# Moving the turned-query and turned-output PSUM evacuations from VectorE to ScalarE, with a uniform slot schedule for queries and output transposes

A Trainium2 kernel in raw Bass, reviewed for correctness before it was run.

## The reference

~~~python
import numpy as np
import jax
import jax.numpy as jnp
def _softmax(x, axis=-1):
    return jax.nn.softmax(x, axis=axis)
def _gelu(x):
    return jax.nn.gelu(x, approximate=True)
def _silu(x):
    return jax.nn.silu(x)
def _sigmoid(x):
    return jax.nn.sigmoid(x)
def _layernorm(x, axis=-1, eps=1e-05):
    m = jnp.mean(x, axis=axis, keepdims=True)
    v = jnp.var(x, axis=axis, keepdims=True)
    return (x - m) / jnp.sqrt(v + eps)
def _scatter_add(tgt, idx, src, axis=0):
    return tgt.at[idx].add(src)
def _segment_sum(src, seg, n):
    return jax.ops.segment_sum(src, seg, n)
kernel_name = 'mk_flamingo_gated_d1_seqx_r4_c88f54'
def setup_inputs(seed: int=0):
    np.random.seed(seed)
    _w = jnp.asarray
    def _rec_inputs():
        import jax
        import jax.numpy as jnp
        _rk = jax.random.key(seed)
        x = -0.0005207 + 1.001 * jax.random.normal(jax.random.fold_in(_rk, 1), (32, 112, 256), jnp.float32)
        _lenS = 112 - jax.random.randint(jax.random.fold_in(_rk, 7), (32,), 0, max(1, 112 // 4) + 1, jnp.int32)
        _lenS2 = 375 - jax.random.randint(jax.random.fold_in(_rk, 8), (32,), 0, max(1, 375 // 4) + 1, jnp.int32)
        _ctx_1024P = jax.random.normal(jax.random.fold_in(_rk, 11), (32, 16, 256), jnp.float32)
        _ctx_1024c = jax.random.dirichlet(jax.random.fold_in(_rk, 511), 0.3 * jnp.ones((16,), jnp.float32), (32, 375))
        _ctx_1024t = jnp.einsum('bsk,bkd->bsd', _ctx_1024c, _ctx_1024P)
        _ctx_1024t = _ctx_1024t * jax.lax.rsqrt(jnp.mean(jnp.square(_ctx_1024t)) + 1e-12) * 0.953939
        ctx_1024 = -0.000514642 + 1.00011 * (_ctx_1024t + 0.3 * jax.random.normal(jax.random.fold_in(_rk, 611), (32, 375, 256), jnp.float32))
        _g = jax.random.normal(jax.random.fold_in(_rk, 9001), (2, 1), jnp.float32)
        _g = jnp.sign(_g) * jnp.maximum(jnp.abs(_g), 1.0) + (_g == 0) * 1.0
        g_xattn = _g[0]
        g_ffn = _g[1]
        return (x, ctx_1024, g_xattn, g_ffn)
    x, ctx_1024, g_xattn, g_ffn = _rec_inputs()
    def _L0_xattn_setup():
        import jax, jax.numpy as jnp
        import numpy as np
        import math
        B, S, D, H = (1, 512, 256, 16)
        DK = D // H
        DH = 64
        LOG_T_MIN = math.log(0.1)
        LOG_T_MAX = math.log(10.0)
        def _linear(x, W, b):
            return x @ W.T + b
        key = jax.random.key(seed)
        ks = jax.random.split(key, 20)
        p = 0.02
        return {'query': jax.random.normal(ks[0], (B, S, D), jnp.float32), 'key': jax.random.normal(ks[1], (B, S, D), jnp.float32), 'value': jax.random.normal(ks[2], (B, S, D), jnp.float32), 'Wq': jax.random.normal(ks[3], (D, D), jnp.float32) * p, 'bq': jax.random.normal(ks[4], (D,), jnp.float32) * p, 'Wk': jax.random.normal(ks[5], (D, D), jnp.float32) * p, 'bk': jax.random.normal(ks[6], (D,), jnp.float32) * p, 'Wv': jax.random.normal(ks[7], (D, D), jnp.float32) * p, 'bv': jax.random.normal(ks[8], (D,), jnp.float32) * p, 'Wo': jax.random.normal(ks[9], (D, D), jnp.float32) * p, 'bo': jax.random.normal(ks[10], (D,), jnp.float32) * p, 'w1': jax.random.normal(ks[11], (DH, 3), jnp.float32) * 0.3, 'b1': jax.random.normal(ks[12], (DH,), jnp.float32) * 0.1, 'w2': jax.random.normal(ks[13], (DH, DH), jnp.float32) * 0.1, 'b2': jax.random.normal(ks[14], (DH,), jnp.float32) * 0.1, 'w3': jax.random.normal(ks[15], (1, DH), jnp.float32) * 0.1, 'b3': jnp.full((1,), (LOG_T_MIN + LOG_T_MAX) / 2, jnp.float32)}
    _L0_xattn_all = _L0_xattn_setup()
    _L0_xattn_in = {k: v for k, v in _L0_xattn_all.items() if k in ('Wq', 'bq', 'Wk', 'bk', 'Wv', 'bv', 'Wo', 'bo', 'w1', 'b1', 'w2', 'b2', 'w3', 'b3')}
    del _L0_xattn_all
    def _L0_ffn_setup():
        import jax, jax.numpy as jnp
        import numpy as np
        HIDDEN = 256
        INNER = 1024
        def _weight_quant(w):
            scale = 1.0 / jnp.clip(jnp.mean(jnp.abs(w)), 1e-05)
            wq = jnp.clip(jnp.round(w * scale), -1.0, 1.0) / scale
            return w + jax.lax.stop_gradient(wq - w)
        def _act_quant(x):
            scale = 127.0 / jnp.clip(jnp.max(jnp.abs(x), axis=-1, keepdims=True), 1e-05)
            xq = jnp.clip(jnp.round(x * scale), -128.0, 127.0) / scale
            return x + jax.lax.stop_gradient(xq - x)
        def _bitlinear(x, w):
            return jnp.einsum('bsi,oi->bso', _act_quant(x), _weight_quant(w))
        key = jax.random.key(seed)
        k0, k1, k2, k3 = jax.random.split(key, 4)
        x = jax.random.normal(k0, (4, 512, HIDDEN), dtype=jnp.float32)
        w_gate = jax.random.normal(k1, (INNER, HIDDEN), dtype=jnp.float32) / np.sqrt(HIDDEN)
        w_up = jax.random.normal(k2, (INNER, HIDDEN), dtype=jnp.float32) / np.sqrt(HIDDEN)
        w_down = jax.random.normal(k3, (HIDDEN, INNER), dtype=jnp.float32) / np.sqrt(INNER)
        return {'x': x, 'w_gate': w_gate, 'w_up': w_up, 'w_down': w_down}
    _L0_ffn_all = _L0_ffn_setup()
    _L0_ffn_in = {k: v for k, v in _L0_ffn_all.items() if k in ('w_gate', 'w_up', 'w_down')}
    del _L0_ffn_all
    return {'x': x, 'ctx_1024': ctx_1024, 'g_xattn': g_xattn, 'g_ffn': g_ffn, 'L0_xattn_Wq': _L0_xattn_in['Wq'], 'L0_xattn_bq': _L0_xattn_in['bq'], 'L0_xattn_Wk': _L0_xattn_in['Wk'], 'L0_xattn_bk': _L0_xattn_in['bk'], 'L0_xattn_Wv': _L0_xattn_in['Wv'], 'L0_xattn_bv': _L0_xattn_in['bv'], 'L0_xattn_Wo': _L0_xattn_in['Wo'], 'L0_xattn_bo': _L0_xattn_in['bo'], 'L0_xattn_w1': _L0_xattn_in['w1'], 'L0_xattn_b1': _L0_xattn_in['b1'], 'L0_xattn_w2': _L0_xattn_in['w2'], 'L0_xattn_b2': _L0_xattn_in['b2'], 'L0_xattn_w3': _L0_xattn_in['w3'], 'L0_xattn_b3': _L0_xattn_in['b3'], 'L0_ffn_w_gate': _L0_ffn_in['w_gate'], 'L0_ffn_w_up': _L0_ffn_in['w_up'], 'L0_ffn_w_down': _L0_ffn_in['w_down']}
def reference(x, ctx_1024, g_xattn, g_ffn, L0_xattn_Wq, L0_xattn_bq, L0_xattn_Wk, L0_xattn_bk, L0_xattn_Wv, L0_xattn_bv, L0_xattn_Wo, L0_xattn_bo, L0_xattn_w1, L0_xattn_b1, L0_xattn_w2, L0_xattn_b2, L0_xattn_w3, L0_xattn_b3, L0_ffn_w_gate, L0_ffn_w_up, L0_ffn_w_down):
    import jax
    import jax.numpy as jnp
    def _L0_xattn_ref(query, key, value, Wq, bq, Wk, bk, Wv, bv, Wo, bo, w1, b1, w2, b2, w3, b3):
        import jax, jax.numpy as jnp
        import numpy as np
        import math
        B, S, D, H = (1, 512, 256, 16)
        DK = D // H
        DH = 64
        LOG_T_MIN = math.log(0.1)
        LOG_T_MAX = math.log(10.0)
        def _linear(x, W, b):
            return x @ W.T + b
        b, sq, d = query.shape
        sk = key.shape[1]
        h, dk = (H, DK)
        Q = _linear(query, Wq, bq).reshape(b, sq, h, dk).transpose(0, 2, 1, 3)
        K = _linear(key, Wk, bk).reshape(b, sk, h, dk).transpose(0, 2, 1, 3)
        V = _linear(value, Wv, bv).reshape(b, sk, h, dk).transpose(0, 2, 1, 3)
        qk = jnp.einsum('bhqd,bhkd->bhqk', Q, K)
        scores = qk / math.sqrt(dk)
        mean_sim = scores.mean(axis=(-2, -1))
        max_sim = scores.max(axis=-1).mean(axis=-1)
        probs = jax.nn.softmax(scores, axis=-1)
        entropy_proxy = jnp.var(probs, axis=-1, ddof=1).mean(axis=-1)
        feats = jnp.stack([mean_sim, max_sim, entropy_proxy], axis=-1)
        hidden = jax.nn.gelu(_linear(feats, w1, b1), approximate=False)
        hidden = jax.nn.gelu(_linear(hidden, w2, b2), approximate=False)
        log_t = jnp.clip(_linear(hidden, w3, b3), LOG_T_MIN, LOG_T_MAX)
        t = jnp.exp(log_t)[..., None]
        attn_scores = qk / (2.0 * t)
        attn = jax.nn.softmax(attn_scores, axis=-1)
        attn = jnp.nan_to_num(attn, nan=0.0)
        out = jnp.einsum('bhqk,bhkd->bhqd', attn, V)
        out = out.transpose(0, 2, 1, 3).reshape(b, sq, d)
        return _linear(out, Wo, bo)
    def _L0_ffn_ref(x, w_gate, w_up, w_down):
        import jax, jax.numpy as jnp
        import numpy as np
        HIDDEN = 256
        INNER = 1024
        def _weight_quant(w):
            scale = 1.0 / jnp.clip(jnp.mean(jnp.abs(w)), 1e-05)
            wq = jnp.clip(jnp.round(w * scale), -1.0, 1.0) / scale
            return w + jax.lax.stop_gradient(wq - w)
        def _act_quant(x):
            scale = 127.0 / jnp.clip(jnp.max(jnp.abs(x), axis=-1, keepdims=True), 1e-05)
            xq = jnp.clip(jnp.round(x * scale), -128.0, 127.0) / scale
            return x + jax.lax.stop_gradient(xq - x)
        def _bitlinear(x, w):
            return jnp.einsum('bsi,oi->bso', _act_quant(x), _weight_quant(w))
        gate = jax.nn.silu(_bitlinear(x, w_gate))
        up = _bitlinear(x, w_up)
        return _bitlinear(gate * up, w_down)
    x = x + jnp.tanh(g_xattn[0]) * _L0_xattn_ref(_layernorm(x, axis=-1), ctx_1024, ctx_1024, L0_xattn_Wq, L0_xattn_bq, L0_xattn_Wk, L0_xattn_bk, L0_xattn_Wv, L0_xattn_bv, L0_xattn_Wo, L0_xattn_bo, L0_xattn_w1, L0_xattn_b1, L0_xattn_w2, L0_xattn_b2, L0_xattn_w3, L0_xattn_b3)
    x = x + jnp.tanh(g_ffn[0]) * _L0_ffn_ref(_layernorm(x, axis=-1), L0_ffn_w_gate, L0_ffn_w_up, L0_ffn_w_down)
    return x
_drawn_inputs = setup_inputs
def setup_inputs(seed=0):
    import zlib
    import numpy as np
    out = dict(_drawn_inputs(seed))
    spreads = {}
    factors = {'L0_xattn_Wq': 8.0,
     'L0_xattn_bq': 8.0,
     'L0_xattn_Wk': 8.0,
     'L0_xattn_bk': 8.0,
     'L0_xattn_bv': 8.0,
     'L0_xattn_bo': 3.462,
     'L0_xattn_w1': 8.0,
     'L0_xattn_b1': 8.0,
     'L0_xattn_w2': 8.0,
     'L0_xattn_b2': 8.0,
     'L0_xattn_w3': 8.0}
    for name, (base, spread) in spreads.items():
        noise = np.random.default_rng([zlib.crc32(name.encode()), seed]).standard_normal(out[name].shape)
        drawn = base * np.exp(spread * noise) if base else spread * noise
        out[name] = jnp.asarray(drawn.astype(out[name].dtype))
    for name, factor in factors.items():
        out[name] = (out[name] * factor).astype(out[name].dtype)
    return out
~~~

## The kernel before

This version passed the check below.

Parts that the change does not touch are left out, as marked.

~~~python
import math
from contextlib import ExitStack
import concourse.bass as bass
from concourse import mybir
F32 = mybir.dt.float32
BF16 = mybir.dt.bfloat16
ALU = mybir.AluOpType
ACT = mybir.ActivationFunctionType
AX = mybir.AxisListType
B, SQ, SK, D = 32, 112, 375, 256
H, DK = 16, 16
P = 128
C = D // P
HG = P // DK
KC = 3
KR = P
KEYS = [min(KR, SK - c * KR) for c in range(KC)]
SKP = KC * KR
VW = 32
F = 1024
FC = F // P
DH = 64
LOG_T_MIN, LOG_T_MAX = math.log(0.1), math.log(10.0)
EPS = 1e-5
ROUND = 1.5 * 2.0 ** 23
FLT_MAX = 3.4028234663852886e38
TWO_ONES = 1.0 + 0x3F80 / 2.0 ** 23
PARTS = 3
K_STACK = [0, 1, 2, 0, 1, 0]
STACK = len(K_STACK) * DK
MROW = STACK
SLOTS = 8
RING = 4
KRING = 6
CRING = 6
VRING = 3
SRING = 8
K_AHEAD = 2
Q_AHEAD = 2
V_LAG = 2
BACK = 26
O_LAG = 4
P_LAG = 5
LN_GROUPS = [(0, 1), (1, 4), (4, 10)]
HOMED = 4
LN2 = math.log(2.0)
TILES = B * SQ // P
GROUP = 2
EARLY_TILES = 22
EARLY_GROUPS = EARLY_TILES // GROUP
TAILED = EARLY_GROUPS + 1
HRING, XRING, X_LAG, T_LAG, Y_LAG, YRING = 4, 8, 2, 3, 6, 4
HHRING = 4
ON_DVE = 7
XSC_MIN = 1e-5 * math.sqrt(EPS)
GROUPS = TILES // GROUP
TAIL = SLOTS * B + 2
def gated_block(nc, x_d, ctx_d, cst, out_d):
    qbounce = nc.dram_tensor("qbounce", (KRING, PARTS, DK * H, SQ), BF16).ap()
    x2_d = nc.dram_tensor("x2_dram", (B, SQ, D), F32).ap()
# ... lines 61 to 63 left out
    with es:
        def sb(name, shape, dt=F32):
            return es.enter_context(nc.sbuf_tensor(name, shape, dt))
        def ps(name, shape, dt=F32):
            return es.enter_context(nc.psum_tensor(name, shape, dt))
        def sem(name):
            return es.enter_context(nc.semaphore(name))
# ... lines 71 to 81 left out
        ctxt = sb("ctxt", [P, CRING, C, SK])
        xn, xnt = sb("xn", [SQ, D]), sb("xnt", [P, C, SQ])
        kp, qp = sb("kp", [P, 2, C, PARTS, SK], BF16), sb("qp", [P, 2, PARTS, C, SQ], BF16)
        kf, qf = sb("kf", [P, C, SK]), sb("qf", [P, C, SQ])
# ... lines 86 to 103 left out
        rl, on, onn, ong = sb("rl", [SQ, H]), sb("on", [SQ, D]), sb("onn", [SQ, D]), sb("ong", [SQ, D])
        ot = sb("ot", [P, C, SQ])
        xa, xm, x2 = sb("xa", [SQ, 2, D]), sb("xm", [SQ, 2, D]), sb("x2", [SQ, 2, D])
        xt = sb("xt", [P, 2, D])
        LN_REST = LN_GROUPS[-1][1]
        PAIRS = (B - LN_REST) // 2
# ... lines 110 to 113 left out
        FW = D * F // P
# ... lines 115 to 141 left out
        hq, hqt = roomy(HRING, F, True), roomy(HRING, F, True)
        ty, yo, xr = roomy(2, D), roomy(YRING, D), roomy(XRING, D)
        def in_half(h):
            return slice(h * FW // 2, (h + 1) * FW // 2)
        def halves(n):
            return [slice(0, F // 2), slice(F // 2, F)] if n == TILES - 1 else [slice(0, F)]
        def step_of(n):
            return n // GROUP if n < TILES - GROUP else n - (TILES - GROUP) // GROUP
        def in_step(j):
            return [n for n in range(TILES) if step_of(n) == j]
        def need(k):
            return (P * k + P - 1) // SQ
        def xqt(k):
            slot = k % (GROUP * TAILED)
            home, at = (in_kp, slot) if slot < 17 else (in_kf, slot - 17) if slot < EARLY_TILES else (in_ctx, slot - EARLY_TILES)
            return home[:, at * D:(at + 1) * D].rearrange("p (c r) -> p c r", c=C)
        p_s = [ps(f"p_s{i}", [P, 2, 512]) for i in range(2)]
        p_t = [ps(f"p_t{i}", [P, 512]) for i in range(2)]
        p_o = ps("p_o", [P, 512])
        p_m = ps("p_m", [P, 512])
        RIDE, RIDE_H, RIDE_G = SK, H // 4 * SQ, H // 4 * SQ + 2 * H
        ride = [p_s[i][:, :, RIDE:RIDE + SQ] for i in range(2)]
        o_acc = p_o[:, 0:H // 4 * SQ].rearrange("p (g q) -> p g q", q=SQ)
        t_m = p_o.ap().bitcast(BF16)[0:PARTS * H, 2 * RIDE_H:2 * RIDE_H + SQ]
        t_h1 = p_o[0:DH, RIDE_H:RIDE_H + 2 * H]
        t_h2 = p_o[0:DH, RIDE_G:RIDE_G + 2 * H]
        t_h3 = p_o[:, RIDE_H:RIDE_H + 2 * H]
        OT_AT = 2
        V_AT = {6: (0, V_LAG), 7: (1, V_LAG), 0: (2, V_LAG + 1)}
        V_COPY_AT = {7: (0, V_LAG), 0: (1, V_LAG + 1), 1: (2, V_LAG + 1)}
        last_ride = p_t[1][:, 0:C * SQ].rearrange("p (c q) -> p c q", c=C)
        tail_ride = p_s[0][:, 1, 0:C * SQ].rearrange("p (c q) -> p c q", c=C)
        zero = p_t[0][:, 511:512]
        p_g, p_u = p_s[0], p_s[1]
        p_y = [p_o, p_m]
        def st_home(r, i):
            return p_s[1][:, i, :] if r + BACK >= TAIL and r % 2 == 1 else p_t[i][:, :]
        def ride_of(t, m5):
            return last_ride if m5 == B - 1 else tail_ride if t >= TAIL else ride[t % 2]
        def p_xq(i):
            home = p_s[0].ap().bitcast(BF16).rearrange("p b k -> p (b k)") if i < EARLY_GROUPS else p_t[1].ap().bitcast(BF16)
            return home[:, 0:GROUP * D].rearrange("p (g c r) -> p g c r", g=GROUP, c=C)
        s_wk, s_wq, s_w = sem("s_k_weights"), sem("s_q_weights"), sem("s_weights")
        s_bk, s_k = sem("s_k_bias"), sem("s_ident")
        s_xs = [sem(f"s_x_rows{i}") for i in range(len(LN_GROUPS))]
        s_xp = [sem(f"s_x_pairs{i}") for i in range(len(passing))]
        s_pbn, s_pag = sem("s_pairs_bn"), sem("s_pairs_aggr")
        s_kd = sem("s_k0_split_chain")
        s_ones = sem("s_ones_rows")
        s_xa, s_xm = [sem(f"s_xa{i}") for i in range(2)], [sem(f"s_xm{i}") for i in range(2)]
        s_x2d = [sem(f"s_x2_in_dram{i}") for i in range(2)]
        s_ctx = [sem(f"s_ctx{i}") for i in range(CRING)]
        s_pre, s_ln, s_lnq = sem("s_setup_dve"), sem("s_ln_dve"), sem("s_ln_sqrt")
        s_prp, s_pra = sem("s_setup_pool"), sem("s_setup_act")
        s_xn, s_xt, s_xtc = sem("s_xn"), sem("s_xt"), sem("s_xt_copied")
        s_kmm, s_kc, s_kx, s_kp2 = (sem(f"s_k_{i}") for i in ("projected", "copied", "split_chain", "split"))
        s_qmm, s_qc, s_qs, s_qx, s_qp2 = (sem(f"s_q_{i}") for i in ("projected", "copied", "summed", "split_chain", "split"))
        s_vmm, s_vc = sem("s_v_projected"), sem("s_v_copied")
        s_kst = [sem(f"s_kstack{i}") for i in range(KRING)]
# ... lines 201 to 207 left out
        s_ob, s_rl, s_on, s_onx, s_ong = (sem(f"s_o_{i}") for i in ("back", "recip", "normed", "guard_chain", "guarded"))
        s_ott, s_otc, s_op, s_xb, s_x2 = sem("s_ot"), sem("s_ot_copied"), sem("s_o_projected"), sem("s_xb"), sem("s_x2")
        s_wl = [sem(f"s_f_weights{i}") for i in range(3)]
        s_gfl, s_abs, s_tot, s_tn, s_scl, s_fw = (sem(f"s_f_{i}") for i in (
# ... lines 212 to 225 left out
        WEIGHTS = 11
        PRP_ONES, PRP_ROWS, PRP_LN2, PRP_VA = 1, 3, 4, 4 + VRING
        WQ, IDB, TGBO, W1B = 2, 3, 1, 4
        WRAW_AT, ABS_AT, TOT_AT, VA_AT = (6, 1, 3), ((13, 14), (9, 10), (11, 12)), 15, (20, 25, 26)
        SCALE_AT, UNCLIPPED_AT, CLIP_ROWS = ((17, 19), (16, 17), (20, 21)), ((25, 26), (18, 19), (24, 24)), 6
        PAIR_AT, PAIR_BN, PAIR_AGGR, ROWS_AT = 2, 10, 11, 9
        TN_TOT, TN_SCALE, TN_TGD = 2, 3, 4
        LN_DONE = 4 * len(LN_GROUPS)
        LN_VPE, LN_ALL = LN_DONE + 1, LN_DONE + 2
        LN_AT, LN_SQRT_AT, LN_RSTD_AT = (None, -16, -6), (None, -13, -4), (None, None, -4)
        FIRST_STACK, X2_AT = -10, -8
        REST_VAR, REST_SQRT, REST_RSTD = 6 * SLOTS + 6, 6 * SLOTS + 7, 7 * SLOTS + 1
        def ln_group(x):
            return next(i for i, (first, end) in enumerate(LN_GROUPS) if first <= x < end)
        def pair_at(t, lag):
            j, off = divmod(t - PAIR_AT - lag, 3)
            return j if off == 0 and 0 <= j < PAIRS else None
        def count(per_batch, n, extra=0):
            return per_batch * n + extra
        def ring_count(per_use, n, ring):
            return per_use * (n // ring + 1)
        ORDER = ["V2", "Q", "K0", "OP", "K1", "OB", "V0", "V1"]
        OF = {"Q": Q_AHEAD, "V0": -V_LAG, "V1": -V_LAG, "V2": -V_LAG - 1, "OP": -P_LAG, "K0": K_AHEAD, "K1": K_AHEAD, "OB": -O_LAG}
        FIRST, FIRST_KEYS = 2, {-16: (0, 0), -14: (0, 1), -12: (1, 0), -10: (1, 1)}
        def k_home(f, c):
            return p_t[c] if f < FIRST else p_m
        def active(piece, n):
            return 0 <= n + OF[piece] < B
        def emptied(piece, n):
            b = n + OF[piece]
            return {
                "Q": (s_qc, count(1, b, 1)),
                "V0": (s_vc, count(3, b, 1)), "V1": (s_vc, count(3, b, 2)), "V2": (s_vc, count(3, b, 3)),
                "K0": (s_kc, count(2, b, 1)), "K1": (s_kc, count(2, b, 2)),
                "OB": (s_on, count(1, b, 1)), "OP": (s_x2, count(1, b, 1)),
            }[piece]
        def before(piece, n):
            at = ORDER.index(piece)
            while n >= -K_AHEAD:
                at -= 1
                if at < 0:
                    n, at = n - 1, SLOTS - 1
                if n >= -K_AHEAD and active(ORDER[at], n) and not (ORDER[at] in ("K0", "K1") and n + K_AHEAD < FIRST):
                    return emptied(ORDER[at], n)
            return None
        def exps_done(t, i):
            return 2 * t + i + 1
        def pair_of(n):
            return n % 2 == 0 and 2 <= n <= B
        def roomy_row(n):
            return pair_of(n) and n < B
        def queries_at(n):
            return 0 if roomy_row(n - 1) else 1
        def turned(t):
            n, p = divmod(t, SLOTS)
            x = n + 1 + Q_AHEAD if p == 7 and pair_of(n) else n + Q_AHEAD if p == 0 and not pair_of(n - 1) else B
            return x if 0 <= x < B else None
        BETWEEN = {SLOTS * (B + 3) + 4: 0, SLOTS * (B + 3) + 6: 1, SLOTS * (B + 3) + 7: 2, SLOTS * (B + 4) + 1: 3, SLOTS * (B + 4) + 2: 4, SLOTS * (B + 4) + 5: 5, SLOTS * (B + 5) + 4: 6, SLOTS * (B + 6) + 4: 7}
        X_AT, SQ_AT = TAIL, 9
        VAR_AT, SQRT_AT, RSTD_AT, RSTD_LATE = SLOTS * B + 6, SLOTS * B + 7, SLOTS * (B + 3) + 2, 18
        IDLE = {TILES: 2, TILES + 3: 1}
        LATE_AT = {10: TAILED, 13: TAILED + 1}
        def stat_slot(b):
            n = b + P_LAG + 2
            return SLOTS * n + 5 if n > B - 2 else SLOTS * (n + n % 2) + 7
        def stat_load_slot(b):
            return SLOTS * (b + P_LAG + 1) + 6 if b + P_LAG + 2 > B - 2 else SLOTS * (b + P_LAG + 2)
        def group_at(t, lag):
            i, odd = divmod(t - X_AT - lag, 2)
            return i if odd == 0 and 0 <= i < TAILED else None
        def timeline(slot, tile):
            for t in range(-SLOTS * K_AHEAD, SLOTS * (B + P_LAG + 1) + 7):
                slot(t)
                if t in BETWEEN:
                    tile(BETWEEN[t])
            for s in range(len(BETWEEN), TILES + Y_LAG + 3):
                tile(s)
        block = es.enter_context(nc.Block())
        @block.sync
        def _(sp):
            def load_ctx(b):
                sp.dma_start(ctxt[:, b % CRING], ctx_d[b].rearrange("(c p) k -> p c k", p=P)).then_inc(s_ctx[b % CRING], 16)
            def load_xa(b):
# ... lines 309 to 349 left out
            def slot(t):
# ... lines 351 to 365 left out
                if p == 5 and 0 <= n - 4 < B:
# ... lines 367 to 371 left out
                    sp.dma_start(xm[:, m % 2, :], x_d[m]).then_inc(s_xm[m % 2], 16)
                if p == 5 and 0 <= n - P_LAG < B:
                    m5 = n - P_LAG
                    sp.wait_ge(s_x2, count(1, m5, 1))
                    sp.dma_start(x2_d[m5], x2[:, m5 % 2, :]).then_inc(s_x2d[m5 % 2], 16)
                if t == FIRST_STACK:
                    stack_first()
# ... lines 379 to 390 left out
                j = pair_at(t, 0)
                if j is not None:
                    load_pair(j)
                if 1 <= t - ROWS_AT + 1 < KRING:
# ... lines 395 to 405 left out
                i = group_at(t, -3)
                if i is not None:
                    if i == 0:
                        sp.wait_ge(s_vmm, count(3, 27, 3))
# ... lines 410 to 436 left out
        def _(pool):
# ... lines 438 to 475 left out
            def slot(t):
                n, p = divmod(t, SLOTS)
                m, m5 = n - O_LAG, n - P_LAG
                if p == 0 and 0 <= n - 1 < B:
                    b = n - 1
# ... lines 481 to 490 left out
                    nc.gpsimd.tensor_tensor(nmp[:, 2], nmr[:, :], nmp[:, 1], ALU.subtract).then_inc(s_mp, 1)
                if p == 1 and pair_of(n - 1):
                    j = (n - 1) // 2
                    pool.wait_ge(s_lt, j)
# ... lines 495 to 499 left out
                if p == 1 and 0 <= m5 < B:
                    if m5 == 0:
                        pool.wait_ge(s_smallw, TGBO)
                    else:
                        pool.wait_ge(s_x2, count(1, m5))
                    pool.wait_ge(s_xm[m5 % 2], ring_count(16, m5, 2))
                    nc.gpsimd.tensor_tensor(xm[:, m5 % 2, :], xm[:, m5 % 2, :], bo[0:SQ, :], ALU.add).then_inc(s_xb, 1)
                if p == 3 and 0 < n + Q_AHEAD < B:
                    split_q(n + Q_AHEAD)
                if p == 2 and pair_of(n):
# ... lines 510 to 533 left out
                    nc.gpsimd.tensor_tensor(fc[:, :], fc[:, :], fe[:, :], ALU.add).then_inc(s_fx, 1)
                if p == 4 and pair_of(n):
                    j = n // 2
                    pool.wait_ge(s_fr, j)
# ... lines 538 to 541 left out
                if (p == 5 and n >= 0 or t == X2_AT) and 1 < n + 3 < B:
                    x = n + 3
                    pool.wait_ge(s_ln, LN_ALL if x >= LN_REST else 4 * ln_group(x) + 4)
                    pool.wait_ge(s_xt, count(1, x))
                    if x >= HOMED:
                        pool.wait_ge(s_xa[x % 2], ring_count(16, x - HOMED, 2))
# ... lines 548 to 550 left out
                if p == 7 and 0 <= m < B:
# ... lines 552 to 554 left out
                    if m > 0:
                        pool.wait_ge(s_ott, count(1, m))
                    pool.wait_ge(s_onx, count(2, m, 2))
                    nc.gpsimd.tensor_tensor(ong[:, :], onn[:, :], on[:, :], ALU.add).then_inc(s_ong, 1)
# ... lines 559 to 584 left out
                i = group_at(t, 2)
                if i is not None:
                    quant_group(i)
            def quant_group(i):
# ... lines 589 to 620 left out
        def _(dve):
# ... lines 622 to 626 left out
            def ln_stats(i):
# ... lines 628 to 634 left out
                chain(last, s_ln, count(4, i, 2))
                chain(nc.vector.tensor_scalar(vpe[0:SQ, first:end], mv[:, first:end, 1], EPS, None, ALU.add), s_ln, count(4, i, 3))
            def ln_rstd(i):
                first, end = LN_GROUPS[i]
# ... lines 639 to 643 left out
            dve.wait_ge(s_wq, 32)
            chain(nc.vector.tensor_scalar(wq[:, :, :], wq[:, :, :], 0.25, None, ALU.mult), s_pre, 1)
            chain(nc.vector.tensor_scalar(bq[:, :], bq[:, :], 0.25, None, ALU.mult), s_pre, WQ)
            def split_first_q():
                lo, mid, hi = (qp[:, 0, i] for i in range(PARTS))
# ... lines 649 to 661 left out
            def setup(t):
# ... lines 663 to 667 left out
                if t == -14:
                    split_first_q()
                    split_first_k()
                    ln_rstd(1)
                    dve.wait_ge(s_xt, 1)
                    nc.vector.tensor_scalar(xn[:, :], x_row(1), mv[:, 1, 0:1], rstd[:, 1:2], ALU.subtract, ALU.mult).then_inc(s_xn, 1)
                if t == -6:
                    dve.wait_ge(s_k, 16)
                    chain(nc.vector.tensor_copy(identb[:, :], ident[:, :]), s_pre, IDB)
                j = pair_at(t, PAIR_BN - PAIR_AT)
                if j is not None:
                    b = LN_REST + 2 * j
                    dve.wait_ge(s_xp[j % len(passing)], ring_count(16, j, len(passing)))
# ... lines 681 to 683 left out
                j = pair_at(t, PAIR_AGGR - PAIR_AT)
                if j is not None:
                    b = LN_REST + 2 * j
                    dve.wait_ge(s_pbn, count(1, j, 1))
# ... lines 688 to 690 left out
                if t == REST_VAR:
                    dve.wait_ge(s_pag, PAIRS)
                    nc.vector.tensor_scalar(vpe[0:SQ, LN_REST:B], mv[:, LN_REST:B, 1], EPS, None, ALU.add).then_inc(s_ln, 1)
                if t == REST_RSTD:
                    dve.wait_ge(s_lnq, len(LN_GROUPS) + 1)
                    nc.vector.reciprocal(rstd[:, LN_REST:B], sdev[0:SQ, LN_REST:B]).then_inc(s_ln, 1)
            def slot(t):
                n, p = divmod(t, SLOTS)
                m, m5 = n - O_LAG, n - P_LAG
                def copy_v(b, ch):
                    if ch == 0 and b < VRING:
# ... lines 702 to 707 left out
                if p in V_COPY_AT:
                    ch, lag = V_COPY_AT[p]
                    if roomy_row(n - 1) and p in (0, 1):
                        if p == 0:
                            copy_v(n - lag, 2)
                    elif 0 <= n - lag < B:
                        copy_v(n - lag, ch)
                if p == queries_at(n) + 1 and 0 <= n + Q_AHEAD < B:
                    b = n + Q_AHEAD
                    dve.wait_ge(s_qmm, count(1, b, 1))
                    if b > 0:
                        dve.wait_ge(s_qp2, count(1, b))
# ... lines 720 to 722 left out
                    nc.vector.tensor_reduce(sumq[:, b % SRING, :], qf[:, :, :], axis=AX.X, op=ALU.add).then_inc(s_qs, 1)
                if p == 4 and 0 <= m5 < B:
                    dve.wait_ge(s_op, count(1, m5, 1))
                    dve.wait_ge(s_xb, count(1, m5, 1))
                    if m5 >= 2:
                        dve.wait_ge(s_x2d[m5 % 2], ring_count(16, m5 - 2, 2))
                    nc.vector.scalar_tensor_tensor(out=x2[:, m5 % 2, :], in0=p_m[0:SQ, 0:D], scalar=tg[0:SQ, 0:1], in1=xm[:, m5 % 2, :],
                                                   op0=ALU.mult, op1=ALU.add).then_inc(s_x2, 1)
                if p == 6 and 0 <= m < B:
                    ob = p_m[0:SQ, 0:H * VW].rearrange("q (h v) -> q h v", v=VW)
                    dve.wait_ge(s_ob, count(1, m, 1))
                    nc.vector.reciprocal(rl[:, :], ob[:, :, DK]).then_inc(s_rl, 1)
                    dve.wait_ge(s_rl, count(1, m, 1))
                    if m > 0:
                        dve.wait_ge(s_ong, count(1, m))
                    nc.vector.tensor_tensor(on[:, :].rearrange("q (h d) -> q h d", d=DK), ob[:, :, 0:DK],
                                            rl[:, :].unsqueeze(2).to_broadcast([SQ, H, DK]), ALU.mult).then_inc(s_on, 1)
                if p == 4 and pair_of(n):
                    j = n // 2
                    dve.wait_ge(s_fx, 9 * (j - 1) + 3)
                    nc.vector.reciprocal(fa[:, :], fa[:, :]).then_inc(s_fr, 1)
                if 0 <= t - 2 < SLOTS * B:
                    nb, pb = divmod(t - 2, SLOTS)
                    for i in range(2):
                        dve.wait_ge(s_e1, exps_done(t - 2, i))
                        last = nc.vector.bn_stats(stats[:, nb % RING, 2 * pb + i], ex[0:SQ, 2 * (t % 2) + i, :])
                    last.then_inc(s_bn, 1)
                if 0 <= t < SLOTS * B:
                    dve.wait_ge(s_s, count(SLOTS, n, p + 1))
                if p == OT_AT and 0 <= m5 < B:
                    dve.wait_ge(s_ott, count(1, m5, 1))
                    if m5 > 0:
                        dve.wait_ge(s_op, count(1, m5))
                    nc.vector.tensor_copy(ot[:, :, :], ride_of(t, m5)).then_inc(s_otc, 1)
                x = turned(t)
                if x is not None:
                    dve.wait_ge(s_xt, count(1, x, 1))
                    if x > 0:
                        dve.wait_ge(s_qmm, count(1, x))
                    nc.vector.tensor_copy(xnt[:, :, :], ride[t % 2]).then_inc(s_xtc, 1)
                if 0 <= t < SLOTS * B:
                    nc.vector.tensor_reduce(nm[:, n % RING, 2 * p:2 * p + 2], p_s[t % 2][0:SQ, :, 0:SK], axis=AX.X, op=ALU.max,
                                            negate=True).then_inc(s_max, 1)
                now = [k for k in range(TILES) if t == stat_slot(need(k))]
                for k in now:
                    dve.wait_ge(s_xl2[k % 2], ring_count(16, k, 2))
                    nc.vector.bn_stats(st2[:, k, :], xt[:, k % 2, :]).then_inc(s_bn2, 1)
                if p == 7 and roomy_row(n):
                    copy_v(n - V_LAG, 1)
                for k in now:
                    dve.wait_ge(s_bn2, k + 1)
                    nc.vector.bn_aggr(mv2[:, k], st2[:, k]).then_inc(s_ag, 1)
                setup(t)
                if t == TOT_AT:
                    dve.wait_ge(s_tot, 1)
                    nc.vector.tensor_scalar(wtot[:, :], p_t[0][:, 0:3], 1.0 / (D * F), None, ALU.mult).then_inc(s_tn, 1)
                    dve.wait_ge(s_tn, 1)
                    nc.vector.tensor_scalar(wtot[:, :], wtot[:, :], 1e-5, None, ALU.max).then_inc(s_tn, 1)
                    dve.wait_ge(s_tn, TN_TOT)
                    nc.vector.reciprocal(wscale[:, :], wtot[:, :]).then_inc(s_tn, 1)
                    dve.wait_ge(s_pra, 2)
                    nc.vector.tensor_tensor(tgd[:, :], tgf[:, :], wtot[:, 2:3], ALU.mult).then_inc(s_tn, 1)
                i = group_at(t, 0)
                if i is not None:
                    x_group(i)
                i = group_at(t, 4)
                if i is not None:
                    copy_group(i)
                if t == VAR_AT:
# ... lines 792 to 794 left out
            def rows_var(first, end, j):
                dve.wait_ge(s_ag, end)
                nc.vector.tensor_scalar(vpe2[:, first:end], mv2[:, first:end, 1], EPS, None, ALU.add).then_inc(s_ln2, 1)
            def rows_scale(first, end, j):
                dve.wait_ge(s_sq2, j + 1)
# ... lines 800 to 803 left out
                dve.wait_ge(s_ln2, count(3, j, 3))
                nc.vector.tensor_scalar(gsc[:, first:end], rstd2[:, first:end], wtot[:, 0:1], None, ALU.mult).then_inc(s_gs, 1)
                nc.vector.tensor_scalar(usc[:, first:end], rstd2[:, first:end], wtot[:, 1:2], None, ALU.mult).then_inc(s_gs, 1)
            def x_group(i):
                of = slice(GROUP * i, GROUP * (i + 1))
# ... lines 809 to 818 left out
                for g in range(GROUP):
                    k = GROUP * i + g
                    if i < TAILED:
                        last = nc.vector.tensor_scalar(fxn[:, i % 2, g], xl[:, i % 2, g], mv2[:, k, 0:1], None, ALU.subtract)
                    else:
                        last = nc.vector.scalar_tensor_tensor(out=fxn[:, i % 2, g], in0=xl[:, i % 2, g], scalar=mv2[:, k, 0:1],
# ... lines 825 to 891 left out
        def _(act):
# ... lines 893 to 913 left out
            def slot(t):
# ... lines 915 to 950 left out
                copying = p in (3, 5) and 0 <= f < B
                if copying and not 0 < t < BACK:
                    copy_k()
                for i in range(1, len(LN_GROUPS)):
                    if t == LN_SQRT_AT[i]:
                        act.wait_ge(s_ln, count(4, i, 3))
                        root(*LN_GROUPS[i])
                if p == 7 and pair_of(n):
                    act.wait_ge(s_h2, n // 2)
                    if n > 2:
# ... lines 961 to 965 left out
                if t == SQRT_AT:
                    act.wait_ge(s_ln2, 1)
                    nc.scalar.activation(sdev2[:, 0:EARLY_TILES], vpe2[:, 0:EARLY_TILES], ACT.Sqrt).then_inc(s_sq2, 1)
                if p == 0 and pair_of(n - 1):
                    act.wait_ge(s_h3, (n - 1) // 2)
                    if n > 3:
                        act.wait_ge(s_ltx, (n - 1) // 2 - 1)
                    nc.scalar.activation(lt[:, :], t_h3, ACT.Identity, bias=b3[:, 0:1]).then_inc(s_lt, 1)
                if p == 2 and pair_of(n - 1):
                    if n == 3:
                        act.wait_ge(s_prp, PRP_LN2)
# ... lines 977 to 979 left out
                if p == 2 and 0 <= n - 1 < B:
                    b = n - 1
                    act.wait_ge(s_mt, count(1, b, 1))
                    if b > 0:
                        act.wait_ge(s_mrow, count(16, b))
                    nc.scalar.copy(nmt[:, :], t_m).then_inc(s_mtc, 1)
                if p == 4 and 0 <= m < B:
                    act.wait_ge(s_pv, count(4, m, 4))
                    if m > 0:
                        act.wait_ge(s_ob, count(1, m))
                    nc.scalar.copy(oa[:, :, :], o_acc).then_inc(s_oc, 1)
                r = t - BACK - 1
                if 0 <= r < SLOTS * B:
                    nr, pr = divmod(r, SLOTS)
                    if r % 2 == 0 and r >= 4:
                        act.wait_ge(s_pv, count(4, nr, pr // 2 - 1))
                    for i in range(2):
                        h = 2 * pr + i
                        act.wait_ge(s_st, count(2 * SLOTS, nr, h + 1))
                        if h == 0 and nr % 2 == 0:
                            act.wait_ge(s_c, nr // 2 + 1)
                        if r == 0 and i == 0:
                            act.wait_ge(s_raw, 5)
                        nc.scalar.activation(pt[:, (2 * r + i) % 8], st_home(r, i)[:, 0:KC * SQ].rearrange("k (c q) -> k c q", c=KC), ACT.Exp,
                                             scale=ct[:, nr % RING, h:h + 1]).then_inc(s_e2, 1)
                if 0 <= t - 1 < SLOTS * B:
                    ne, pe_ = divmod(t - 1, SLOTS)
                    act.wait_ge(s_max, count(SLOTS, ne, pe_ + 1))
                    if t - 1 >= 2:
                        act.wait_ge(s_bn, count(SLOTS, ne, pe_ - 1))
                    for i in range(2):
                        h = 2 * pe_ + i
                        nc.scalar.activation(ex[0:SQ, 2 * ((t - 1) % 2) + i, :], p_s[(t - 1) % 2][0:SQ, i, 0:SK], ACT.Exp,
                                             bias=nm[:, ne % RING, h:h + 1]).then_inc(s_e1, 1)
                if copying and 0 < t < BACK:
                    copy_k()
                for i in (1, 2, 0):
                    for h in range(2):
                        half = in_half(h)
                        if t == ABS_AT[i][h]:
                            act.wait_ge(s_wl[i], 16)
                            nc.scalar.activation(wq8[i][:, half], wraw[i][:, half], ACT.Abs, accum_out=wsum[:, h, i:i + 1]).then_inc(s_abs, 1)
                        if t == SCALE_AT[i][h] and i > 0:
                            act.wait_ge(s_tn, TN_SCALE)
                            nc.scalar.activation(wraw[i][:, half], wraw[i][:, half], ACT.Copy, scale=wscale[:, i:i + 1], bias=ROUND).then_inc(s_scl, 1)
                        if t == UNCLIPPED_AT[i][h] and (i, h) != (2, 1):
                            if i == 0:
                                act.wait_ge(s_sc0, 2)
                            else:
                                act.wait_ge(s_scl, 2 * i)
                            act.wait_ge(s_abs, 6)
                            nc.scalar.activation(wq8[i][:, half], wraw[i][:, half], ACT.Copy, bias=-ROUND).then_inc(s_raw, 1)
                if p == 6 and pair_of(n):
                    act.wait_ge(s_h1, n // 2)
                    if n == 2:
                        act.wait_ge(s_w, 16 * WEIGHTS)
# ... lines 1036 to 1038 left out
                i = group_at(t, 1)
                if i is not None:
                    round_group(i)
            def round_group(i):
# ... lines 1043 to 1076 left out
        def _(pe):
# ... lines 1078 to 1080 left out
            def take(piece, n):
                free = before(piece, n)
                if free is not None:
                    pe.wait_ge(*free)
            def first_key(f, c):
# ... lines 1086 to 1094 left out
            def slot(t):
                n, p = divmod(t, SLOTS)
                m, m5, f = n - O_LAG, n - P_LAG, n + K_AHEAD
                mm = nc.tensor.matmul
                if t >= SLOTS * B:
                    pe.wait_ge(s_e1, exps_done(min(t - 2, SLOTS * B - 1), 1))
                back, x = p == OT_AT and 0 <= m5 < B, turned(t)
                if back:
                    pe.wait_ge(s_ong, count(1, m5, 1))
                    if m5 == B - 1:
                        pe.wait_ge(s_e2, 2 * SLOTS * B)
                        pe.wait_ge(s_gc, TAILED)
                if x is not None:
                    if x == 0:
                        pe.wait_ge(s_k, 16)
                    else:
                        pe.wait_ge(s_xtc, count(1, x))
                    pe.wait_ge(s_xn, count(1, x, 1))
                if 0 <= t < SLOTS * B and p == 0:
                    pe.wait_ge(s_kst[n % KRING], ring_count(192, n, KRING))
                    pe.wait_ge(s_qst[n % KRING], ring_count(48, n, KRING))
                for i in range(2):
# ... lines 1117 to 1119 left out
                    if back:
                        turn = nc.tensor.transpose(ride_of(t, m5)[:, i, :], ong[:, i * P:(i + 1) * P], ident[0:SQ, 0:SQ])
                        if last:
                            turn.then_inc(s_ott, 1)
                    if x is not None:
                        turn = nc.tensor.transpose(ride[t % 2][:, i, :], xn[:, i * P:(i + 1) * P], ident[0:SQ, 0:SQ])
                        if last:
                            turn.then_inc(s_xt, 1)
                    if 0 <= t < SLOTS * B:
                        h = 2 * p + i
                        scores = mm(p_s[t % 2][0:SQ, i, 0:SK], qst[n % KRING][0:STACK, h, :], kst[n % KRING][0:STACK, h, 0:SK], start=True, stop=True)
                        if last:
                            scores.then_inc(s_s, 1)
                if x is not None and t in FIRST_KEYS:
                    first_key(*FIRST_KEYS[t])
                r = t - BACK
# ... lines 1136 to 1168 left out
                if 0 <= r < SLOTS * B and t >= TAIL:
                    scores_t()
                if p == 1 and pair_of(n - 1):
                    pe.wait_ge(s_lt, (n - 1) // 2)
                if p == 3 and 0 <= n - 1 < B:
# ... lines 1174 to 1176 left out
                if p == 1 and 0 <= n - 1 < B:
# ... lines 1178 to 1182 left out
                    nc.tensor.transpose(t_m, nmp[:, :, :].rearrange("q r h -> q (r h)"), identb[0:SQ, 0:SQ]).then_inc(s_mt, 1)
                if p == 7 and pair_of(n):
                    pe.wait_ge(s_g1, n // 2)
                    mm(t_h2, w2t[:, :], hid1[:, :], start=True, stop=True).then_inc(s_h2, 1)
                if p == queries_at(n) and active("Q", n):
                    take("Q", n)
                    if n + Q_AHEAD == 0:
                        pe.wait_ge(s_pre, WQ)
                    pe.wait_ge(s_xtc, count(1, n + Q_AHEAD, 1))
                    for c in range(C):
                        for k in range(C):
                            last = mm(p_m[:, c * SQ:(c + 1) * SQ], wq[:, k, c * P:(c + 1) * P], xnt[:, k, :], start=(k == 0), stop=(k == C - 1))
                    last.then_inc(s_qmm, 1)
                def value(ch, v, row):
                    take(f"V{ch}", row)
# ... lines 1198 to 1201 left out
                    last.then_inc(s_vmm, 1)
                if p in V_AT and active(f"V{V_AT[p][0]}", n) and not (p == 0 and roomy_row(n - 1)):
                    value(V_AT[p][0], n - V_AT[p][1], n)
                if p == 3 and active("OP", n):
                    take("OP", n)
                    pe.wait_ge(s_otc, count(1, m5, 1))
                    for k in range(C):
                        last = mm(p_m[0:SQ, 0:D], ot[:, k, :], wo[:, k, :], start=(k == 0), stop=(k == C - 1))
                    last.then_inc(s_op, 1)
                if t in FIRST_KEYS and p != 0:
                    first_key(*FIRST_KEYS[t])
# ... lines 1213 to 1276 left out
            def tile(s):
                n = s
                if 0 <= n < TILES:
                    pe.wait_ge(s_gc, count(1, n // GROUP, 1))
                    if n == 0:
                        pe.wait_ge(s_gc, EARLY_GROUPS)
                        pe.wait_ge(s_otc, B - 1)
                        pe.wait_ge(s_fw, 6)
                    else:
# ... lines 1286 to 1311 left out
                if s - 4 in LATE_AT:
                    if LATE_AT[s - 4] == TAILED:
                        pe.wait_ge(s_otc, B)
                    transpose_group(LATE_AT[s - 4])
            timeline(slot, tile)
def kernel(x, ctx_1024, g_xattn, g_ffn, L0_xattn_Wq, L0_xattn_bq, L0_xattn_Wk, L0_xattn_bk, L0_xattn_Wv, L0_xattn_bv,
# ... lines 1318 to 1328 left out
    arrays = {
# ... lines 1330 to 1339 left out
        "ident": np.eye(P, dtype=np.float32), "hmask": np.tile(np.eye(HG, dtype=np.float32), (DK, 1)),
# ... lines 1341 to 1343 left out
    aps = {k[:-5]: nc.dram_tensor(k, a.shape, mybir.dt.from_np(a.dtype), kind="ExternalInput").ap() for k, a in arrays.items()}
    out = nc.dram_tensor("out_dram", (B, SQ, D), F32, kind="ExternalOutput").ap()
# ... lines 1346 to 1348 left out
~~~

## The change

The change takes two PSUM-to-SBUF copies per batch row, the transposed normalised queries (`xnt`) and the transposed attention output (`ot`), off VectorE and gives them to ScalarE for the steady part of the timeline. ScalarE makes each copy just before the exponentials of the same score slot, after that slot's row maxima are known. To make the schedule uniform, the queries of every row but the first two are transposed at slot 7 of the row before, every row's are projected at slot 1, and the output transpose moves from slot 2 to slot 1. VectorE keeps the copies before slot 0 and after the last score slot.

~~~diff
--- before.py
+++ after.py
@@ -165,9 +165,9 @@
         t_m = p_o.ap().bitcast(BF16)[0:PARTS * H, 2 * RIDE_H:2 * RIDE_H + SQ]
         t_h1 = p_o[0:DH, RIDE_H:RIDE_H + 2 * H]
         t_h2 = p_o[0:DH, RIDE_G:RIDE_G + 2 * H]
         t_h3 = p_o[:, RIDE_H:RIDE_H + 2 * H]
-        OT_AT = 2
+        OT_AT = 1
         V_AT = {6: (0, V_LAG), 7: (1, V_LAG), 0: (2, V_LAG + 1)}
         V_COPY_AT = {7: (0, V_LAG), 0: (1, V_LAG + 1), 1: (2, V_LAG + 1)}
         last_ride = p_t[1][:, 0:C * SQ].rearrange("p (c q) -> p c q", c=C)
         tail_ride = p_s[0][:, 1, 0:C * SQ].rearrange("p (c q) -> p c q", c=C)
@@ -274,12 +274,12 @@
             return n % 2 == 0 and 2 <= n <= B
         def roomy_row(n):
             return pair_of(n) and n < B
         def queries_at(n):
-            return 0 if roomy_row(n - 1) else 1
+            return 1
         def turned(t):
             n, p = divmod(t, SLOTS)
-            x = n + 1 + Q_AHEAD if p == 7 and pair_of(n) else n + Q_AHEAD if p == 0 and not pair_of(n - 1) else B
+            x = n + 1 + Q_AHEAD if p == 7 and n >= -1 else n + Q_AHEAD if p == 0 and n < 0 else B
             return x if 0 <= x < B else None
         BETWEEN = {SLOTS * (B + 3) + 4: 0, SLOTS * (B + 3) + 6: 1, SLOTS * (B + 3) + 7: 2, SLOTS * (B + 4) + 1: 3, SLOTS * (B + 4) + 2: 4, SLOTS * (B + 4) + 5: 5, SLOTS * (B + 5) + 4: 6, SLOTS * (B + 6) + 4: 7}
         X_AT, SQ_AT = TAIL, 9
         VAR_AT, SQRT_AT, RSTD_AT, RSTD_LATE = SLOTS * B + 6, SLOTS * B + 7, SLOTS * (B + 3) + 2, 18
@@ -748,15 +748,15 @@
                         last = nc.vector.bn_stats(stats[:, nb % RING, 2 * pb + i], ex[0:SQ, 2 * (t % 2) + i, :])
                     last.then_inc(s_bn, 1)
                 if 0 <= t < SLOTS * B:
                     dve.wait_ge(s_s, count(SLOTS, n, p + 1))
-                if p == OT_AT and 0 <= m5 < B:
+                if p == OT_AT and 0 <= m5 < B and t >= SLOTS * B:
                     dve.wait_ge(s_ott, count(1, m5, 1))
                     if m5 > 0:
                         dve.wait_ge(s_op, count(1, m5))
                     nc.vector.tensor_copy(ot[:, :, :], ride_of(t, m5)).then_inc(s_otc, 1)
                 x = turned(t)
-                if x is not None:
+                if x is not None and t < 0:
                     dve.wait_ge(s_xt, count(1, x, 1))
                     if x > 0:
                         dve.wait_ge(s_qmm, count(1, x))
                     nc.vector.tensor_copy(xnt[:, :, :], ride[t % 2]).then_inc(s_xtc, 1)
@@ -1004,8 +1004,18 @@
                                              scale=ct[:, nr % RING, h:h + 1]).then_inc(s_e2, 1)
                 if 0 <= t - 1 < SLOTS * B:
                     ne, pe_ = divmod(t - 1, SLOTS)
                     act.wait_ge(s_max, count(SLOTS, ne, pe_ + 1))
+                    x, m5 = turned(t - 1), ne - P_LAG
+                    if x is not None:
+                        act.wait_ge(s_xt, count(1, x, 1))
+                        act.wait_ge(s_qmm, count(1, x))
+                        nc.scalar.copy(xnt[:, :, :], ride[(t - 1) % 2]).then_inc(s_xtc, 1)
+                    if pe_ == OT_AT and 0 <= m5 < B:
+                        act.wait_ge(s_ott, count(1, m5, 1))
+                        if m5 > 0:
+                            act.wait_ge(s_op, count(1, m5))
+                        nc.scalar.copy(ot[:, :, :], ride_of(t - 1, m5)).then_inc(s_otc, 1)
                     if t - 1 >= 2:
                         act.wait_ge(s_bn, count(SLOTS, ne, pe_ - 1))
                     for i in range(2):
                         h = 2 * pe_ + i
~~~

## The check

The check is the build for the chip, then a run in the instruction-level simulator with its race detector on. The run must end, and the outputs must be finite and agree with the reference within bounds. The ways it can end:

A. it passes
B. a data race: two accesses to the same memory (SBUF, PSUM or DRAM) that nothing orders, a PSUM bank conflict among them
C. a semaphore race: a wait that different increments can meet, or an increment or clear that is not ordered with a wait and can change what the wait sees
D. deadlock or hang: instructions wait on each other for ever, whether the build finds the cycle, the simulator stops, or the run times out
E. NaN or inf turns up in an output or on the way
F. wrong values: finite, but they differ from the reference by more than the check allows
G. a read of memory that was never written or still holds another tile's data, or an access out of bounds
H. the build refuses the kernel: no space, an operand or instruction that the hardware rules do not allow, or a check of the builder such as low-precision accumulation
I. the chip stops the program with an error

## The review, before the run

**New schedule.** `turned` now gives x=0 at t=-16, x=1 at t=-8, x=2 at t=-1, then x=n+3 at t=8n+7 up to x=31 at t=231. Each x appears once and in order. VectorE copies x=0..2 (`t < 0`); ScalarE copies x=3..31. Output transposes sit at t=8n+1: ScalarE copies m5=0..26 (t=41..249), VectorE m5=27..31 (t=257..289). No copy is lost or doubled.

**Semaphore counts.** `s_xtc` takes three VectorE increments, then ScalarE's. The fourth follows `s_max` of t=7, which VectorE raises after its third copy. `s_otc` passes from ScalarE to VectorE through `s_op` and `s_ott`. Both are ordered.

**Reuse of `xnt` and `ot`.** ScalarE waits `s_qmm` >= x and `s_op` >= m5 before overwriting. Safe.

**Deadlock.** For n >= 0, PE at 8n+7 needs `xn` from Pool slot 8n+5, which waits among others for the previous transpose. PE at 8n+1 needs `ong` from Pool slot 8n-1. The projection at 8n+1 needs ScalarE slot 8n. For m5=31 at t=289, `ong` comes from Pool slot 287 and the twelfth group copy from VectorE slot 284. No cycle found.

**Projection at slot 1 everywhere.** `take("Q")` still waits for V2's copy, made in VectorE slot 0 or 1. VectorE's query copy follows in slot 2, ahead of what K0 needs.

**Steady-state banks.** A ride shares both banks of `p_s[t%2]` with the scores. ScalarE copies after `s_max` (so after `s_s`) and before its own exps. PE's next write there should wait `s_e1` of t-2 in the elided lines. Safe.

**Numerics and initialisation.** The copies stay fp32, and the transposes write all 128 partitions and both halves.

**Start edge, the least trusted place.** Query x=2 used to ride at t=0 in `ride[0]`. There VectorE passed `dve.wait_ge(s_s, ...)` first, and its later `s_max` held back the exps and hence PE at t=2.

Now x=2 rides at t=-1, and -1 % 2 = 1, so it lies in `p_s[1]`, columns 375:487 of both banks. VectorE copies it in slot -1, with no `s_s` wait because t < 0. PE next writes `p_s[1]` with the t=1 scores, columns 0:375 of the same banks and partitions 0:112.

The natural guard, `exps_done(t - 2, i)`, is i-1 at t=1, so it holds nothing. The `s_kst[0]` and `s_qst[0]` waits at t=0 concern stacks that SP and ScalarE start around slot -10 from splits made in slots -14 and -12. The `s_xtc` >= 3 wait belongs to the projection at t=1, which is issued after that slot's scores. Nothing visible orders VectorE's read before PE's score write.

VectorE also has the group-2 statistics and reciprocal to finish before slot -1, so its copy can run late. x=0 and x=1 do not have this hole, because their projections wait `s_xtc` at t=-15 and t=-7, before any score.

**Tail edge, same shape.** m5=27 used t=258 >= `TAIL`, hence `tail_ride` in `p_s[0]`. At t=257 < 258 it takes `ride[1]`, copied by VectorE. At t=259, r=233 is odd, so `st_home` gives `p_s[1]` and `scores_t()` writes columns 0:336 of those banks. PE's `s_otc` >= 28 wait comes later in that slot, under OP. The `s_e1` wait there concerns ScalarE's exps only. An elided wait could close this edge.

**Consequence.** The columns are disjoint, so values survive. But PE writing a bank while VectorE reads it is a bank conflict: the Trainium skill's PSUM page says collisions go by bank and 32-partition quadrant, disjoint columns included. The remaining doubt is whether the checker works at bank granularity on unordered pairs, or sees only real overlap in time.

A 0.26, B 0.62, C 0.03, D 0.03, E 0.01, F 0.02, G 0.01, H 0.01, I 0.01

Forecast: B

## The result

The version failed with a data race.

~~~text
PsumBankConflict: PSUM bank conflict (core 0): DVE READ(p_s1) and the earlier PE WRITE(p_s1) both use PSUM bank 2, partitions 0-31, and nothing orders them: the earlier instruction is PE instruction #37 and engine DVE is only synchronized with PE instructions through #34. Two engines may not access one 2048-byte PSUM bank within the same 32-partition quadrant at the same time, reads included and whether or not their bytes overlap (here partitions 0-111 on PE and 0-127 on DVE): the bank is one single-ported RAM per partition and the hardware does not arbitrate. On trn2 the NEFF runs to completion and NRT reports TRAINIUM_NC_ERROR_TYPE_PSUM_COLLISION (NRT_EXEC_COMPLETED_WITH_ERR, code 1004), a colliding read can return corrupted data and a colliding Activation or DVE write is mostly dropped; measured for every pairing of a PE write, an Activation read or write and a DVE read or write in one block, clean across quadrants and across banks. Order the two with a semaphore wait, or put them on different banks. (neuron-cc's scheduler fences such pairs, in a pass concourse does not run; Tile serializes the accesses to each PSUM bank.)
Prior Instruction I-10001 :  PE Matmult out=[dt.float32@p_s1_set:[[1024, 112], [1, 375]]] in=[dt.bfloat16@kst_set+768:[[36864, 96], [1, 375]], dt.bfloat16@qst0_set+224:[[1792, 96], [1, 112]]] start_tensor_calc=True stop_tensor_calc=True tile_size=(128, 128) tile_position=(0, 0) 
Current Instruction I-3684 : DVE TensorCopy wait:S[s_q_projected]>=2 out=[dt.float32@xnt_set:[[224, 128], [1, 224]]] in=[dt.float32@p_s1_set+375:[[1024, 128], [512, 2], [1, 112]]]  update:S[s_xt_copied]++1
~~~

## The repair

A later version passed the same check. Against the failing version:

~~~diff
--- before.py
+++ after.py
@@ -171,19 +171,19 @@
         V_COPY_AT = {7: (0, V_LAG), 0: (1, V_LAG + 1), 1: (2, V_LAG + 1)}
         last_ride = p_t[1][:, 0:C * SQ].rearrange("p (c q) -> p c q", c=C)
         tail_ride = p_s[0][:, 1, 0:C * SQ].rearrange("p (c q) -> p c q", c=C)
         zero = p_t[0][:, 511:512]
         p_g, p_u = p_s[0], p_s[1]
         p_y = [p_o, p_m]
         def st_home(r, i):
             return p_s[1][:, i, :] if r + BACK >= TAIL and r % 2 == 1 else p_t[i][:, :]
         def ride_of(t, m5):
-            return last_ride if m5 == B - 1 else tail_ride if t >= TAIL else ride[t % 2]
+            return last_ride if m5 == B - 1 else tail_ride if t >= SLOTS * B else ride[t % 2]
         def p_xq(i):
             home = p_s[0].ap().bitcast(BF16).rearrange("p b k -> p (b k)") if i < EARLY_GROUPS else p_t[1].ap().bitcast(BF16)
             return home[:, 0:GROUP * D].rearrange("p (g c r) -> p g c r", g=GROUP, c=C)
         s_wk, s_wq, s_w = sem("s_k_weights"), sem("s_q_weights"), sem("s_weights")
         s_bk, s_k = sem("s_k_bias"), sem("s_ident")
         s_xs = [sem(f"s_x_rows{i}") for i in range(len(LN_GROUPS))]
         s_xp = [sem(f"s_x_pairs{i}") for i in range(len(passing))]
         s_pbn, s_pag = sem("s_pairs_bn"), sem("s_pairs_aggr")
         s_kd = sem("s_k0_split_chain")
@@ -272,19 +272,19 @@
             return 2 * t + i + 1
         def pair_of(n):
             return n % 2 == 0 and 2 <= n <= B
         def roomy_row(n):
             return pair_of(n) and n < B
         def queries_at(n):
             return 1
         def turned(t):
             n, p = divmod(t, SLOTS)
-            x = n + 1 + Q_AHEAD if p == 7 and n >= -1 else n + Q_AHEAD if p == 0 and n < 0 else B
+            x = n + 1 + Q_AHEAD if p == 7 and n >= 0 else n + Q_AHEAD if p == 0 and n <= 0 else B
             return x if 0 <= x < B else None
         BETWEEN = {SLOTS * (B + 3) + 4: 0, SLOTS * (B + 3) + 6: 1, SLOTS * (B + 3) + 7: 2, SLOTS * (B + 4) + 1: 3, SLOTS * (B + 4) + 2: 4, SLOTS * (B + 4) + 5: 5, SLOTS * (B + 5) + 4: 6, SLOTS * (B + 6) + 4: 7}
         X_AT, SQ_AT = TAIL, 9
         VAR_AT, SQRT_AT, RSTD_AT, RSTD_LATE = SLOTS * B + 6, SLOTS * B + 7, SLOTS * (B + 3) + 2, 18
         IDLE = {TILES: 2, TILES + 3: 1}
         LATE_AT = {10: TAILED, 13: TAILED + 1}
         def stat_slot(b):
             n = b + P_LAG + 2
             return SLOTS * n + 5 if n > B - 2 else SLOTS * (n + n % 2) + 7
~~~

## Which parts matter

Each of these was run through the same check:

- only the part of the repair at lines 180 to 180 (from `return last_ride if m5 == B - 1 else tail_ride if t >= TAIL else ride[`) of the failing version: failed with a data race, as before
- only the part of the repair at lines 281 to 281 (from `x = n + 1 + Q_AHEAD if p == 7 and n >= -1 else n + Q_AHEAD if p == 0 a`) of the failing version: failed with a data race ("PsumBankConflict: PSUM bank conflict (core 0): PE WRITE(p_s1) and the earlier DVE READ(p_s1) both use PSUM bank 2, partitions 0-31, and nothing orders them: the earlier instruction is DVE instruction #1154 and engine PE is only synchronized with DVE instructions through #1148. Two engines may not access one 2048-byte PSUM bank within the same 32-partition quadrant at the same time, reads included and whether or not their bytes overlap (here partitions 0-127 on DVE and 0-127 on PE): the bank is one single-ported RAM per partition and the hardware does not")

## Why

**The fault.** The new `turned` moves one query transpose across the start of the scores:

`x = n + 1 + Q_AHEAD if p == 7 and n >= -1 else n + Q_AHEAD if p == 0 and n < 0 else B`

For n = -1, p = 7 it gives x = 2 at t = -1. Before the change x = 2 rode at t = 0.

A ride lives in `ride[t % 2]`. Since -1 % 2 is 1, x = 2 now sits in `p_s[1]`, columns 375 to 486 of both its banks. VectorE copies it in slot -1 because of `if x is not None and t < 0:`.

**The instructions named.** The DVE copy waits `S[s_q_projected]>=2`, which is `count(1, x)` for x = 2.

The PE write reads `kst_set+768` and `qst0_set+224`. With rows of `SKP` = 384 and `SQ` = 112 elements, both offsets give h = 2. That means p = 1, i = 0, and ring slot 0 is n = 0 on its first use, so this is the first score matmul of t = 1.

The printed numbers agree. If #34 is the second transpose of x = 2, then #35 and #36 are the two scores of t = 0, and #37 is the first score of t = 1.

**Why nothing orders them.** VectorE's wait on `s_xt` covers PE only through that transpose. PE's next write of `p_s[1]` is the t = 1 score. Each score buffer is recycled through the exponentials of two slots earlier (before the last score slot that wait is in lines left out), and t = 1 is the first score slot to use `p_s[1]`, so there are none. PE first waits for `s_xtc` >= 3 in the projection, which follows the scores in that slot.

The old ride at t = 0 was fenced. VectorE copied it before raising `s_max` for t = 0. The exponentials wait for that `s_max`, and the t = 2 scores in `p_s[0]` follow those exponentials.

**A second fault at the tail.** `OT_AT = 1` moves the transpose of m5 = 27 from t = 258, which equals `TAIL`, to t = 257. The test `tail_ride if t >= TAIL` then picks `ride[1]`. At t = 259, r = 233 is odd, so `st_home` sends the transposed scores to `p_s[1]`. `scores_t()` stands before the OP block, whose wait is `s_otc` >= 28.

**What the repair does.** Two lines, both needed.

- The `turned` line puts x = 2 back at t = 0, in `p_s[0]`. `t < 0` is then false on VectorE, so ScalarE makes this copy after `s_max` of t = 0 and before its own exponentials. The steady-state fence covers it.
- The `ride_of` line uses `tail_ride` from t >= `SLOTS * B`, so m5 = 27 goes to bank 1 of `p_s[0]`. The odd transposed scores do not use that buffer. PE has already waited there for all the score exponentials.

Both are cures: the unordered pair no longer shares a bank.

**What the part runs decide.** With only the `ride_of` line, the run failed with a data race, as before. With only the `turned` line, it failed on a PE write of `p_s1` after DVE instruction #1154, with 128 partitions on each side. That fits the tail pair: under the repaired `turned`, VectorE's only ride copy from `p_s[1]` is m5 = 27, and the score matmuls cover only 112 partitions.

The ScalarE copies, the uniform `queries_at` and the `t` conditions on VectorE needed no change. The repair leaves them as they were, and that version passed.

**Not settled.** The second message is cut off before it names the two instructions, so tying it to t = 257 and t = 259 is an inference from partition counts and schedule. No run shows whether either pair would overlap in time on a chip.

## On a chip

It could do harm: the Trainium skill's PSUM page reports that a TensorE write and a VectorE read meeting in one bank and quadrant raise `PSUM_COLLISION` even when the columns are disjoint, and that colliding reads mostly return wrong data. Here that would spoil the third row's queries or the output of row 27. It needs the two accesses to overlap in time, and nothing shown measures that for this kernel.

## The review in hindsight

The review was right in letter and place. What decided it was asking in which buffer x = 2 now rides ("-1 % 2 = 1, so it lies in `p_s[1]`") and then what holds PE back at the first use of that buffer. Its arithmetic, that `exps_done(t - 2, i)` is i-1 at t = 1 and "holds nothing", is consistent with the PE and DVE instructions in the tool's message.

It also found the tail edge, with the slot numbers that the code gives, 257 against 259. It left open that an elided wait might close it. The run with only the `turned` line repaired indicates that none does.

One sentence is too strong: "The columns are disjoint, so values survive." That holds for the simulator's data at most. The PSUM page the review relied on says that accesses to disjoint columns collide too, and that colliding reads mostly return wrong data.

## What to carry to other kernels

When a schedule moves a PSUM user by one slot, recompute which ping-pong buffer it lands in, and recheck every threshold written in slot numbers, here t = 0 and `TAIL`. A guard that waits on the use two slots earlier protects nothing at the first use of each buffer, so work out the first and last trips separately. Compare accesses by bank and quadrant, not by columns, and after finding one unfenced edge look for its twin at the other end: here either repair alone still failed.
